# A change to a kernel

A Trainium2 kernel in raw Bass. Each change is traced through the code before it is run; then its result is given, and at the end why.

## The inputs

From the reference program:

~~~python
kernel_name = 'mk_conv_seq_d1_conv_nhwc768_1b4fcf'
_drawn_inputs = setup_inputs
def setup_inputs(seed: int = 0):
    np.random.seed(seed)
    _w = jnp.asarray
    def _rec_inputs():
        import jax
        import jax.numpy as jnp
        _gk = jax.random.key(seed)
        x = -4.65e-05 + 0.9999 * jax.random.normal(jax.random.fold_in(_gk, 1), (4, 128, 128, 768), jnp.float32)
        return x
    x = _rec_inputs()
    def _L0_conv_setup():
        import jax, jax.numpy as jnp
        import numpy as np
        HIDDEN = 768
        NUM_BLOCKS = 8
        BLOCK = HIDDEN // NUM_BLOCKS
        FACTOR = 1
        LAMBDA = 0.01
        SCALE = 0.02
        def _softshrink(v, lam):
            return jnp.sign(v) * jnp.maximum(jnp.abs(v) - lam, 0.0)
        key = jax.random.key(seed)
        k0, k1, k2, k3, k4 = jax.random.split(key, 5)
        B, H, W, C = (4, 128, 128, HIDDEN)
        x = jax.random.normal(k0, (B, H, W, C), dtype=jnp.float32)
        w1 = SCALE * jax.random.normal(k1, (2, NUM_BLOCKS, BLOCK, BLOCK * FACTOR), dtype=jnp.float32)
        b1 = SCALE * jax.random.normal(k2, (2, NUM_BLOCKS, BLOCK * FACTOR), dtype=jnp.float32)
        w2 = SCALE * jax.random.normal(k3, (2, NUM_BLOCKS, BLOCK * FACTOR, BLOCK), dtype=jnp.float32)
        b2 = SCALE * jax.random.normal(k4, (2, NUM_BLOCKS, BLOCK), dtype=jnp.float32)
        return {'x': x, 'w1': w1, 'b1': b1, 'w2': w2, 'b2': b2}
    _L0_conv_all = _L0_conv_setup()
    _L0_conv_in = {k: v for k, v in _L0_conv_all.items() if k in ('w1', 'b1', 'w2', 'b2', )}
    del _L0_conv_all
    return {
        "x": x,
        "L0_conv_w1": _L0_conv_in["w1"],
        "L0_conv_b1": _L0_conv_in["b1"],
        "L0_conv_w2": _L0_conv_in["w2"],
        "L0_conv_b2": _L0_conv_in["b2"],
    }
def setup_inputs(seed=0):
    import zlib
    import numpy as np
    out = dict(_drawn_inputs(seed))
    spreads = {}
    factors = {'L0_conv_b1': 8.0}
    for name, (base, spread) in spreads.items():
        noise = np.random.default_rng([zlib.crc32(name.encode()), seed]).standard_normal(out[name].shape)
        drawn = base * np.exp(spread * noise) if base else spread * noise
        out[name] = jnp.asarray(drawn.astype(out[name].dtype))
    for name, factor in factors.items():
        out[name] = (out[name] * factor).astype(out[name].dtype)
    return out
~~~

## The kernel

This version passes the check below.

~~~python
from contextlib import ExitStack
import numpy as np
import concourse.bass as bass
from concourse import mybir
F32 = mybir.dt.float32
F32R = mybir.dt.float32r
ALU = mybir.AluOpType
ACT = mybir.ActivationFunctionType
IMAGES, SIZE, HIDDEN, BLOCKS = 4, 128, 768, 8
BLOCK = HIDDEN // BLOCKS
UNITS = IMAGES * BLOCKS
HALF = SIZE // 2
LAMBDA = 0.01
FW_EVEN, FW_ODD, FH, IH, IH_FIRST, FLIP_RE, FLIP_IM, IW_COS, IW_SIN = (slice(SIZE * i, SIZE * (i + 1)) for i in range(9))
GROUPS = [(1, 2, 3, 4), (5, 6, 7, 8), (0, None, HALF, None)] + [tuple(range(k, k + 4)) for k in range(9, HALF - 3, 4)]
GROUPS += [(HALF - 3, HALF - 2, HALF - 1, None)]
NS = len(GROUPS)
REAL = 2
PITCH = SIZE + 4
TILE_ROWS = 3 * SIZE // 4
MIDDLE = TILE_ROWS // 2
THIRD = BLOCK // 3
SPREAD = SIZE // 4
A_ROWS = 4
NA = TILE_ROWS // A_ROWS
CHUNK = 4
NQ = BLOCK // CHUNK
RING = 4
BATCH = 2
LATE = 2
NF = NQ - LATE
F_SLOTS = [(0, HALF + 1), (HALF + 1, SIZE)]
PIECES = [(1, 11), (12, 23), (24, 35), (36, 47)]
NP = len(PIECES)
FOLD_ROWS = 6
NFOLD = 2 * NP
A_ORDER = [g for t in range(NP) for b in range(3) for g in ((t, b), (2 * NP - 1 - t, b))]
def group_rows(t, b):
    if t < NP:
        return [12 * t + 3 * i + b for i in range(A_ROWS)]
    return [j if j < TILE_ROWS else MIDDLE for j in (12 * t + 3 * i + 3 - b for i in range(A_ROWS))]
def group_slots(t, b):
    if t < NP:
        return 16 * t + 4 * b, 16 * t + 12
    if t < 2 * NP - 1:
        return 16 * t + 1 + 4 * b, 16 * t + 13
    return 16 * t + (4 * b if b else 1), 16 * t + 12
def image_row(j):
    return 4 * (j // 3) + (0, 1, 3)[j % 3]
def slot_rows():
    rows = [0] * SIZE
    for t, b in A_ORDER:
        own, spread = group_slots(t, b)
        for i, j in enumerate(group_rows(t, b)):
            rows[HALF if j == MIDDLE else own + i] = image_row(j)
            rows[spread + i] = 4 * (4 * t + i) + 2
    return rows
def sum_rows(b):
    own = [image_row(j) for j in range(TILE_ROWS)]
    spread = [4 * i + 2 for i in range(SPREAD)]
    last = spread[SPREAD // 2:]
    if b == 0:
        last = last[-1:] + last[:-1]
    return spread[:SPREAD // 2] + own + last
A_ACT = [at for at in range(NA) if at % 2 == 0 or at == NA - 3]
A_DVE = [at for at in range(NA) if at not in A_ACT]
EARLY = 18
INNER = (48, 81)
SEGMENTS = [(0, 0, BLOCK, 0, 0), (0, BLOCK, SIZE, 1, 0), (1, 0, HALF, 1, SIZE - BLOCK), (1, HALF, SIZE, 0, 0),
            (2, 0, BLOCK - HALF, 0, HALF), (2, BLOCK - HALF, SIZE, 1, 0)]
W2_COLUMNS = [tile * 2 * BLOCK for tile, *_ in SEGMENTS]
NEGATED = [(BLOCK, SIZE, 0), (0, HALF, 2 * BLOCK), (BLOCK - HALF, HALF, 4 * BLOCK), (HALF, SIZE, 4 * BLOCK)]
def constants():
    k = np.arange(SIZE)
    cos = np.cos(2 * np.pi * np.outer(k, k) / SIZE)
    sin = np.sin(2 * np.pi * np.outer(k, k) / SIZE)
    kw = np.arange(1, HALF)
    even, odd = np.zeros((SIZE, SIZE)), np.zeros((SIZE, SIZE))
    even[:, 0], even[:, 1] = cos[:, 0], cos[:, HALF]
    odd[:, -2], odd[:, -1] = cos[:, 0], cos[:, HALF]
    for w in kw:
        re = 4 * ((w - 1) // 2) + (w - 1) % 2
        im = re + (2 if w < HALF - 1 else 1)
        even[:, 2 + re], even[:, 2 + im] = cos[:, w], -sin[:, w]
        odd[:, re], odd[:, im] = sin[:, w], cos[:, w]
    fh = np.concatenate([cos[:HALF + 1], sin[HALF + 1:]])
    fh[[0, HALF]] /= 2
    ih = np.concatenate([cos[:, :HALF + 1], -sin[:, HALF + 1:]], axis=1)
    iw_cos, iw_sin = np.zeros((SIZE, SIZE)), np.zeros((SIZE, SIZE))
    iw_cos[-2], iw_cos[-1] = cos[0], cos[HALF]
    iw_sin[-2], iw_sin[-1] = -cos[0], -cos[HALF]
    iw_cos[0:-2:2], iw_cos[1:-2:2] = 2 * cos[kw], -2 * sin[kw]
    iw_sin[0:-2:2], iw_sin[1:-2:2] = -2 * sin[kw], -2 * cos[kw]
    flip = np.eye(SIZE)[(-k) % SIZE]
    scale = 1.0 / SIZE
    parts = [even * scale, odd * scale, fh[slot_rows()], ih[:, sum_rows(1)], ih[:, sum_rows(0)], (np.eye(SIZE) + flip) / 2, (np.eye(SIZE) - flip) / 2,
             iw_cos * scale, iw_sin * scale]
    return np.concatenate(parts, axis=1).astype(np.float32)
def fourier_mlp(nc, x, w1, b1, w2, b2, dft, out):
    with ExitStack() as ctx:
        def sb(name, shape, dtype=F32):
            return ctx.enter_context(nc.sbuf_tensor(name, shape, dtype))
        def sem(name):
            return ctx.enter_context(nc.semaphore(name))
        xs = [sb(f"x{i}", [SIZE, TILE_ROWS, SIZE]) for i in range(2)]
        spectrum = sb("spectrum", [SIZE, SIZE * PITCH])
        U = spectrum[:, :].rearrange("p (s j) -> p s j", j=PITCH)
        whole = [sb(f"whole{i}", [SIZE, 2, SIZE, 2]) for i in range(2)]
        halved = [sb(f"halved{i}", [SIZE, SIZE, 2]) for i in range(2)]
        mixed = [sb(f"mixed{i}", [SIZE, 2, 2, 2 * BLOCK]) for i in range(2)]
        hidden = [sb(f"hidden{i}", [SIZE, 2, 2, SIZE]) for i in range(2)]
        middle = [sb(f"middle{i}", [SIZE, 2, SIZE]) for i in range(2)]
        excess = sb("excess", [SIZE, BLOCK, 8])
        real_kw = sb("real_kw", [SIZE, BLOCK, 6])
        sums_high, sums_low = (sb(f"sums_{x}", [SIZE, RING, SIZE, CHUNK], F32R) for x in ("high", "low"))
        doubled = sb("doubled", [SIZE, FOLD_ROWS, SIZE])
        mats = sb("mats", [SIZE, 7 * SIZE])
        iw_high, iw_low = (sb(f"iw_{x}", [SIZE, 2, SIZE], F32R) for x in ("high", "low"))
        w1_whole = [sb(f"w1_whole{i}", [SIZE, 2, BLOCK]) for i in range(2)]
        w1_halved = [sb(f"w1_halved{i}", [SIZE, 2, BLOCK]) for i in range(2)]
        w2t = [sb(f"w2t{i}", [SIZE, 6 * BLOCK]) for i in range(2)]
        over = sb("over", [SIZE, 1])
        half = sb("half", [SIZE, 1])
        b1t = [sb(f"b1t{i}", [SIZE, 3]) for i in range(2)]
        b2_rows = [sb(f"b2_rows{i}", [SIZE, 2, BLOCK]) for i in range(2)]
        psum = ctx.enter_context(nc.psum_tensor("psum", [SIZE, 8, 512], F32))
        def bank(i, p=SIZE, n=512):
            return psum[0:p, i, 0:n]
        E_BANKS, F_BANKS = 3, [0, 1, 7]
        AHEAD = 2
        def bank_a(at):
            return bank(2 + at if at < AHEAD else (4, 7, 5, 6)[(at - AHEAD) % 4])
        def banks_b(s):
            return 6 if s == 1 else 0
        def bank_b(s, k):
            if s == 1:
                return bank_d(s)[:, 2 * k:2 * k + 2]
            return bank(banks_b(s) + k // 2)[:, (k % 2) * 2 * BLOCK:(k % 2 + 1) * 2 * BLOCK]
        def both_b(s, i=None):
            if s == 1:
                return psum[:, banks_b(s):banks_b(s) + 2, 4 * i * SIZE // 2:4 * (i + 1) * SIZE // 2].rearrange(
                    "p y (r n) -> p y r n", r=2)[:, :, :, 0:BLOCK]
            return psum[:, banks_b(s):banks_b(s) + 2, 0:4 * BLOCK].rearrange("p y (i o) -> p i y o", i=2)
        bank_c = bank(2).rearrange("p (y i h) -> p y i h", y=2, i=2)
        middle_c = bank(3, SIZE, 2 * SIZE).rearrange("p (i h) -> p i h", i=2)
        def bank_d(s):
            pair = psum[:, 4 + 2 * (s % 2):6 + 2 * (s % 2), :].rearrange("p y n -> p (y n)")
            return pair.rearrange("p (q n) -> p q n", q=8)[:, :, 0:BLOCK]
        def rows_d(s):
            return 8 if None not in GROUPS[s] else 6
        def parts_d(s):
            return bank_d(s).rearrange("p q c -> p c q")[:, :, 0:rows_d(s)]
        bank_flip = bank(0, SIZE, 2 * BLOCK).rearrange("p (k c) -> p k c", k=2)
        def bank_e(q):
            return bank(4 + q % E_BANKS).rearrange("p (c h) -> p h c", h=SIZE)
        def bank_f(q):
            return bank(F_BANKS[q % len(F_BANKS)] if q < NF else 2 + q - NF).rearrange("p (h c) -> p h c", c=CHUNK)
        def spread_sums(q):
            first = bank_f(q)[:, 0]
            return bass.AP(first.tensor, first.offset, [first.ap[0], [(SIZE - SPREAD // 2) * CHUNK, 2], [CHUNK, SPREAD // 2], [1, CHUNK]])
        def spread_part(t, q):
            b, c = divmod(q * CHUNK, THIRD)
            second = (MIDDLE, MIDDLE + 2, MIDDLE + 1)[b]
            first = t[:, b, BLOCK + c:BLOCK + c + CHUNK]
            return bass.AP(first.tensor, first.offset, [first.ap[0], [(second - b) * SIZE, 2], [3 * SIZE, SPREAD // 2], [1, CHUNK]])
        x_loaded = [[sem(f"x_loaded{i}_{p}") for p in range(NP)] for i in range(2)]
        half_set, x_halved = sem("half_set"), sem("x_halved")
        x_folded = [sem(f"x_folded{i}") for i in range(2)]
        x_stored = [[sem(f"x_stored{i}_{p}") for p in range(NP)] for i in range(2)]
        w_loaded = [sem(f"w_loaded{i}") for i in range(2)]
        W_LOADS = 7 + 3 * len(SEGMENTS) + 1
        W_SIGNS = 2 + len(NEGATED)
        mats_loaded, iw_loaded = sem("mats_loaded"), sem("iw_loaded")
        iw_split = sem("iw_split")
        padding_set = sem("padding_set")
        w_negated = sem("w_negated")
        middle_done = sem("middle_done")
        u_zeroed = sem("u_zeroed")
        early_gathered, first_halved = sem("early_gathered"), sem("first_halved")
        whole_gathered, halved_gathered = sem("whole_gathered"), sem("halved_gathered")
        a_done, act_copied, dve_copied = sem("a_done"), sem("act_copied"), sem("dve_copied")
        b_done, b_copied = sem("b_done"), sem("b_copied")
        c_done, relu_done = sem("c_done"), sem("relu_done")
        d_done, excess_done, shrunk = sem("d_done"), sem("excess_done"), sem("shrunk")
        seeded = sem("seeded")
        flip_done, flip_copied = sem("flip_done"), sem("flip_copied")
        e_done, high_copied, low_copied = sem("e_done"), sem("high_copied"), sem("low_copied")
        f_done, f_added, f_late_added = sem("f_done"), sem("f_added"), sem("f_late_added")
        pool_steps, dve_sums = sem("pool_steps"), sem("dve_sums")
        unfold_even, unfolded = sem("unfold_even"), sem("unfolded")
        block = ctx.enter_context(nc.Block())
        PAIRS = UNITS // 2
        UNROLL = 2
        PER_IMAGE = BLOCKS // 2
        def channels(m, par):
            return bass.ds((m % PER_IMAGE) * (2 * BLOCK) + par * BLOCK, BLOCK)
        def pixels(t, m, par):
            return t[m // PER_IMAGE].rearrange("h w c -> w h c")[:, :, channels(m, par)]
        def mirrored(t, lo, hi):
            return t[:, TILE_ROWS - hi:TILE_ROWS - lo + 1, :][:, ::-1, :]
        def transfers(t, view, p):
            r, j = 16 * p, 12 * p
            for k, step in enumerate((0, 1, 3)):
                yield t[:, j + k:j + 12:3, 0:BLOCK], view[:, r + step:r + 16:4]
            for b in range(3):
                yield t[:, j + b:j + 12:3, BLOCK:], view[:, r + 2:r + 16:4, b * THIRD:(b + 1) * THIRD]
            r, j, n = SIZE - 16 - r, TILE_ROWS - 12 - j, A_ROWS if p > 0 else A_ROWS - 1
            for k, step in ((1, 1), (2, 3)):
                yield t[:, j + k:j + 12:3, 0:BLOCK], view[:, r + step:r + 16:4]
            yield t[:, j + 3:j + 3 * n + 1:3, 0:BLOCK], view[:, r + 4:r + 4 * n + 1:4]
            for b in range(3):
                k = n if b == 0 else A_ROWS
                yield (t[:, j + 3 - b:j + 1 - b + 3 * k:3, BLOCK:],
                       view[:, r + 2:r + 4 * k:4, b * THIRD:(b + 1) * THIRD])
            if p == 0:
                yield t[:, MIDDLE, 0:BLOCK], view[:, HALF]
                yield t[:, MIDDLE, BLOCK:], view[:, SIZE - 2, 0:THIRD]
        TRANSFERS = [14] + [12] * (NP - 1)
        def columns(s):
            return [k for k, kw in enumerate(GROUPS[s]) if kw is not None]
        def first_parts(lo, hi):
            j = 2 + 2 * GROUPS[0][0]
            return U[:, lo:hi, j:j + 8].rearrange("p s (y c r) -> p c y s r", y=2, c=2)
        def pairs(s):
            return 1 if GROUPS[s][1] is None else 2
        def evict_views(g):
            (t, b), (own, spread) = g, group_slots(*g)
            j = 2 if t < NP else 4
            third = U[b * THIRD:(b + 1) * THIRD, spread:spread + A_ROWS, j:j + SIZE]
            if g == (2 * NP - 1, 0):
                return U[0:BLOCK, own:own + A_ROWS - 1, j:j + SIZE], U[0:BLOCK, HALF:HALF + 1, 2:SIZE + 2], third
            return U[0:BLOCK, own:own + A_ROWS, j:j + SIZE], third
        def load_w(engine, m, par):
            blk = (m % PER_IMAGE) * 2 + par
            def put(dst, src):
                engine.dma_start(dst, src).then_inc(w_loaded[par], 16)
            put(w1_whole[par][0:BLOCK], w1[:, blk].rearrange("r i o -> i r o"))
            for t, lo, rows in ((w1_whole, BLOCK, slice(HALF, BLOCK)), (w1_halved, 0, slice(0, HALF)),
                                (w1_halved, HALF, slice(0, HALF))):
                for half in range(2):
                    put(t[par][lo:lo + rows.stop - rows.start, half], w1[half ^ 1, blk, rows])
            for (tile, lo, hi, r, c), col in zip(SEGMENTS, W2_COLUMNS):
                rows = slice(c, c + hi - lo)
                for half in range(2):
                    put(w2t[par][lo:hi, col + half * BLOCK:col + (half + 1) * BLOCK], w2[half ^ r, blk, rows])
                with nc.allow_non_contiguous_dma(reason="a bias on each partition"):
                    put(b1t[par][lo:hi, tile:tile + 1], b1[r, blk, rows].unsqueeze(1))
            put(b2_rows[par][:, :, :], b2[:, blk].partition_broadcast(SIZE))
        @block.sync
        def _(sp):
            def load_piece(m, par, p):
                for tile, image in transfers(xs[par], pixels(x, m, par), p):
                    sp.dma_start(tile, image).then_inc(x_loaded[par][p], 16)
            def store_piece(m, par, p):
                sp.wait_ge(unfolded, (m * 2 + par) * NP + (p + 1))
                for tile, image in transfers(xs[par], pixels(out, m, par), p):
                    sp.dma_start(image, tile).then_inc(x_stored[par][p], 16)
            sp.dma_start(mats[:, :], dft[:, 0:7 * SIZE]).then_inc(mats_loaded, 16)
            sp.dma_start(excess[:, :, :].rearrange("p a b -> p (a b)")[:, 0:2 * SIZE],
                         dft[:, 7 * SIZE:]).then_inc(iw_loaded, 16)
            for p in range(NP):
                load_piece(0, 0, p)
            for p in range(NP):
                load_piece(0, 1, p)
            load_w(sp, 0, 1)
            with sp.Fori(0, PAIRS - 1) as m:
                for par in range(2):
                    for p in range(NP + 1):
                        if p < NP:
                            store_piece(m, par, p)
                        if p > 0:
                            sp.wait_ge(x_stored[par][p - 1], (m + 1) * (16 * TRANSFERS[p - 1]))
                            load_piece(m + 1, par, p - 1)
                        if p == 0:
                            load_w(sp, m + 1, par)
            for par in range(2):
                for p in range(NP):
                    store_piece(PAIRS - 1, par, p)
            for par in range(2):
                for p in range(NP):
                    sp.wait_ge(x_stored[par][p], PAIRS * (16 * TRANSFERS[p]))
        @block.gpsimd
        def _(pool):
            def fold(m, par):
                t = xs[par]
                steps = (m * 2 + par - 1) * (2 * NFOLD)
                for i in range(NFOLD):
                    lo, hi = max(i * FOLD_ROWS, 1), i * FOLD_ROWS + (FOLD_ROWS - 1)
                    if i % 2 == 0:
                        pool.wait_ge(x_loaded[par][i // 2], (m + 1) * (16 * TRANSFERS[i // 2]))
                    up, down, twice = t[:, lo:hi + 1, :], mirrored(t, lo, hi), doubled[:, 0:hi + 1 - lo]
                    if i > 0:
                        pool.wait_ge(x_folded[par], m * NFOLD + i)
                    else:
                        ends, odd, twice_odd = t[:, 0:MIDDLE + 1:MIDDLE, 0:BLOCK], t[:, MIDDLE, BLOCK:], doubled[:, FOLD_ROWS - 1, BLOCK:]
                        pool.tensor_tensor(ends, ends, ends, ALU.add)
                        pool.tensor_tensor(twice_odd, odd, odd, ALU.add)
                        pool.tensor_tensor(t[:, 0, BLOCK:], t[:, 0, BLOCK:], odd, ALU.add)
                    pool.tensor_tensor(twice, down, down, ALU.add).then_inc(pool_steps, 1)
                    pool.tensor_tensor(up, up, down, ALU.add).then_inc(pool_steps, 1)
                    pool.wait_ge(pool_steps, steps + 2 * (i + 1))
                    if i == 0:
                        pool.tensor_tensor(odd, t[:, 0, BLOCK:], twice_odd, ALU.subtract)
                    pool.tensor_tensor(down, up, twice, ALU.subtract).then_inc(x_folded[par], 1)
            def halve(n, par):
                part = xs[par][:, :, BLOCK:]
                pool.wait_ge(first_halved, n + 1)
                pool.tensor_tensor(part, part, half[:, :].unsqueeze(2).broadcast_to([SIZE, TILE_ROWS, THIRD]),
                                   ALU.mult).then_inc(x_halved, 1)
            pool.memset(half[:, :], 0.5).then_inc(half_set, 1)
            pool.wait_ge(half_set, 1)
            halve(0, 0)
            fold(0, 1)
            with pool.Fori(1, PAIRS) as m:
                for par in range(2):
                    pool.wait_ge(x_folded[1 - par], (m + par) * NFOLD)
                    halve(m * 2 + par - 1, 1 - par)
                    fold(m, par)
            halve(UNITS - 1, 1)
        @block.scalar
        def _(act):
            def gather(s):
                w, h, first = whole[s % 2], halved[s % 2], GROUPS[s][0]
                if s == REAL:
                    re, im = (U[:, :, j:j + 2].rearrange("p s k -> p k s") for j in (2, SIZE + 2))
                    act.activation(w[0:BLOCK, :, :, 0], re[0:BLOCK], ACT.Copy)
                    act.activation(w[BLOCK:SIZE, :, :, 0], im[HALF:BLOCK], ACT.Copy).then_inc(whole_gathered, 1)
                    act.activation(h[0:HALF, :, 0], im[0:HALF, 0], ACT.Copy)
                    act.activation(h[HALF:SIZE, :, 0], im[0:HALF, 1], ACT.Copy).then_inc(halved_gathered, 1)
                    return
                j = 2 + 2 * first
                if s == 0:
                    act.activation(w[0:BLOCK, :, slice(*INNER)], first_parts(*INNER)[0:BLOCK, 0], ACT.Copy).then_inc(whole_gathered, 1)
                    return
                if GROUPS[s][3] is None:
                    act.activation(w[0:BLOCK, 0], U[0:BLOCK, :, j:j + 2], ACT.Copy)
                    act.activation(w[BLOCK:SIZE, 0], U[HALF:BLOCK, :, j + 2:j + 4], ACT.Copy)
                    act.activation(w[0:BLOCK, 1, :, 0], U[0:BLOCK, :, j + 4], ACT.Copy)
                    act.activation(w[BLOCK:SIZE, 1, :, 0], U[HALF:BLOCK, :, j + 5], ACT.Copy).then_inc(whole_gathered, 1)
                    act.activation(h[0:HALF], U[0:HALF, :, j + 2:j + 4], ACT.Copy)
                    act.activation(h[HALF:SIZE, :, 0], U[0:HALF, :, j + 5], ACT.Copy).then_inc(halved_gathered, 1)
                    return
                parts = U[:, :, j:j + 8].rearrange("p s (y c r) -> p c y s r", y=2, c=2)
                act.activation(w[0:BLOCK], parts[0:BLOCK, 0], ACT.Copy)
                act.activation(w[BLOCK:SIZE], parts[HALF:BLOCK, 1], ACT.Copy).then_inc(whole_gathered, 1)
                act.activation(h[0:HALF], parts[0:HALF, 1, 0], ACT.Copy)
                act.activation(h[HALF:SIZE], parts[0:HALF, 1, 1], ACT.Copy).then_inc(halved_gathered, 1)
            def forward(n):
                for at in A_ACT:
                    act.wait_ge(a_done, n * NA + (at + 1))
                    src = bank_a(at).rearrange("p (s j) -> p s j", s=A_ROWS)
                    rows, third = evict_views(A_ORDER[at])
                    act.activation(rows, src[0:BLOCK], ACT.Copy)
                    act.activation(third, src[BLOCK:], ACT.Copy).then_inc(act_copied, 1)
            def layers(m, par, n):
                act.wait_ge(u_zeroed, n + 2)
                act.wait_ge(act_copied, (n + 1) * len(A_ACT))
                act.wait_ge(dve_copied, (n + 1) * len(A_DVE))
                gather(0)
                act.wait_ge(w_loaded[par], (m + 1) * W_LOADS * 16)
                for s in range(NS + 2):
                    if s + 1 < NS:
                        if s >= 1:
                            act.wait_ge(b_done, n * NS + s)
                        gather(s + 1)
                    for stage in ("sums", "tiles") if s < NS else ("tiles", "sums"):
                        if stage == "sums" and s >= 2:
                            t = s - 2
                            act.wait_ge(d_done, n * NS + (t + 1))
                            if t >= 1:
                                act.wait_ge(shrunk, n * NS + t)
                            act.activation(excess[:, :, 0:rows_d(t)], parts_d(t), ACT.Relu,
                                           bias=over[:, 0:1]).then_inc(excess_done, 1)
                        if stage == "tiles" and 1 <= s <= NS:
                            t = s - 1
                            act.wait_ge(c_done, n * NS + (t + 1))
                            tiles = hidden[t % 2]
                            act.activation(tiles[:, 0, 0:pairs(t)], bank_c[:, 0, 0:pairs(t)], ACT.Relu,
                                           bias=b1t[par][:, 0:1]).then_inc(relu_done, 1)
                            k = pairs(t) if None not in GROUPS[t] else 1
                            act.activation(tiles[:, 1, 0:k], bank_c[:, 1, 0:k], ACT.Relu,
                                           bias=b1t[par][:, 2:3]).then_inc(relu_done, 1)
                act.wait_ge(flip_done, n + 1)
                act.activation(U[:, 0:BLOCK, SIZE + 2:].rearrange("p c k -> p k c"), bank_flip,
                               ACT.Copy).then_inc(flip_copied, 1)
            def inverse(n):
                for q in range(NQ):
                    act.wait_ge(e_done, n * NQ + (q + 1))
                    act.activation(sums_high[:, q % RING], bank_e(q), ACT.Copy).then_inc(high_copied, 1)
            def body(loop, unit, last=False):
                m, par = loop * UNROLL + (unit + 1) // 2, (unit + 1) % 2
                n = m * 2 + par
                inverse(n - 1)
                forward(n)
                layers(m, par, n)
            load_w(act, 0, 0)
            forward(0)
            layers(0, 0, 0)
            with act.Fori(0, PAIRS // UNROLL - 1) as loop:
                for unit in range(2 * UNROLL):
                    body(loop, unit)
            for unit in range(2 * UNROLL - 1):
                body(PAIRS // UNROLL - 1, unit, last=unit == 2 * UNROLL - 2)
            inverse(UNITS - 1)
        @block.vector
        def _(dve):
            dve.memset(over[:, :], -LAMBDA).then_inc(padding_set, 1)
            iw = excess[:, :, :].rearrange("p a b -> p (a b)")[:, 0:2 * SIZE].rearrange("p (a b) -> p a b", a=2)
            dve.wait_ge(iw_loaded, 16)
            dve.tensor_copy(iw_high[:, :, :], iw).then_inc(iw_split, 1)
            dve.wait_ge(iw_split, 1)
            dve.tensor_tensor(iw_low[:, :, :], iw, iw_high[:, :, :], ALU.subtract).then_inc(iw_split, 1)
            t = xs[0]
            for i, (lo, hi) in enumerate(PIECES):
                up, down = t[:, lo:hi + 1, :], mirrored(t, lo, hi)
                dve.wait_ge(x_loaded[0][i], 16 * TRANSFERS[i])
                if i == 0:
                    ends, odd = t[:, 0:MIDDLE + 1:MIDDLE, 0:BLOCK], t[:, MIDDLE, BLOCK:]
                    dve.tensor_tensor(ends, ends, ends, ALU.add)
                    dve.tensor_tensor(t[:, 0, BLOCK:], t[:, 0, BLOCK:], odd, ALU.add)
                dve.tensor_tensor(up, up, down, ALU.add).then_inc(dve_sums, 1)
                dve.wait_ge(dve_sums, i + 1)
                if i == 0:
                    dve.scalar_tensor_tensor(odd, odd, -2.0, t[:, 0, BLOCK:], op0=ALU.mult, op1=ALU.add)
                dve.scalar_tensor_tensor(down, down, -2.0, up, op0=ALU.mult, op1=ALU.add).then_inc(x_folded[0], 2)
            dve.memset(U[0:BLOCK, HALF + 1:SIZE, 2:4], 0.0).then_inc(u_zeroed, 1)
            def unfold_step(n, par, k):
                x_unit, (lo, hi) = xs[par], PIECES[k // 2]
                up, down = x_unit[:, lo:hi + 1, :], mirrored(x_unit, lo, hi)
                if k == 0:
                    dve.wait_ge(f_added, n * NF + NF)
                    dve.wait_ge(f_late_added, n * LATE + LATE)
                even, odd = x_unit[:, 0, BLOCK:], x_unit[:, MIDDLE, BLOCK:]
                if k % 2 == 0:
                    if k == 0:
                        dve.tensor_tensor(even, even, odd, ALU.add)
                    dve.tensor_tensor(up, up, down, ALU.add).then_inc(unfold_even, 1)
                else:
                    dve.wait_ge(unfold_even, n * NP + (k // 2 + 1))
                    if k == 1:
                        dve.scalar_tensor_tensor(odd, odd, -2.0, even, op0=ALU.mult, op1=ALU.add)
                    dve.scalar_tensor_tensor(down, down, -2.0, up, op0=ALU.mult, op1=ALU.add).then_inc(unfolded, 1)
            def prepare_step(m, par, k):
                if k == 0:
                    dve.wait_ge(w_loaded[par], (m + 1) * W_LOADS * 16)
                if k < 2:
                    part = (w1_whole[par][BLOCK:SIZE, 0], w1_halved[par][:, 0])[k]
                    dve.tensor_scalar(part, part, -1.0, None, ALU.mult).then_inc(w_negated, 1)
                else:
                    lo, hi, col = NEGATED[k - 2]
                    part = w2t[par][lo:hi, col:col + BLOCK]
                    dve.tensor_scalar(part, part, -1.0, None, ALU.mult).then_inc(w_negated, 1)
            def forward(n):
                dve.memset(U[0:BLOCK, 0:HALF + 1, SIZE + 2:SIZE + 4], 0.0).then_inc(u_zeroed, 1)
                for at in A_DVE:
                    dve.wait_ge(a_done, n * NA + (at + 1))
                    src = bank_a(at).rearrange("p (s j) -> p s j", s=A_ROWS)
                    views = evict_views(A_ORDER[at])
                    if len(views) == 3:
                        dve.tensor_copy(views[0], src[0:BLOCK, 0:A_ROWS - 1])
                        dve.tensor_copy(views[1], src[0:BLOCK, A_ROWS - 1:])
                    else:
                        dve.tensor_copy(views[0], src[0:BLOCK])
                    dve.tensor_copy(views[-1], src[BLOCK:]).then_inc(dve_copied, 1)
                    if at in (EARLY - 1, EARLY + 1):
                        dve.wait_ge(act_copied, n * len(A_ACT) + EARLY // 2)
                        dve.wait_ge(dve_copied, n * len(A_DVE) + EARLY // 2)
                        lo, hi = (0, INNER[0]) if at < EARLY else (INNER[1], SIZE)
                        parts = first_parts(lo, hi)
                        dve.tensor_copy(whole[0][0:BLOCK, :, lo:hi], parts[0:BLOCK, 0])
                        dve.tensor_copy(whole[0][BLOCK:SIZE, :, lo:hi], parts[HALF:BLOCK, 1]).then_inc(early_gathered, 1)
                        for y in range(2):
                            dve.tensor_copy(halved[0][y * HALF:(y + 1) * HALF, lo:hi], parts[0:HALF, 1, y])
                dve.wait_ge(act_copied, (n + 1) * len(A_ACT))
                dve.wait_ge(dve_copied, (n + 1) * len(A_DVE))
                parts = first_parts(*INNER)
                dve.tensor_copy(whole[0][BLOCK:SIZE, :, slice(*INNER)], parts[HALF:BLOCK, 1]).then_inc(early_gathered, 1)
                dve.tensor_copy(halved[0][0:HALF, slice(*INNER)], parts[0:HALF, 1, 0])
                dve.tensor_copy(halved[0][HALF:SIZE, slice(*INNER)], parts[0:HALF, 1, 1]).then_inc(first_halved, 1)
            def layers(m, par, n, first, last):
                for s in range(NS + 2):
                    if s < NS:
                        k = pairs(s)
                        dve.wait_ge(b_done, n * NS + (s + 1))
                        if s == 1:
                            for i in range(2):
                                flat = mixed[s % 2][:, i].rearrange("p y (r o) -> p y r o", r=2)
                                copied = dve.tensor_copy(flat, both_b(s, i))
                        else:
                            copied = dve.tensor_copy(mixed[s % 2][:, 0:k], both_b(s)[:, 0:k])
                        copied.then_inc(b_copied, 1)
                    for stage in ("sums", "tiles") if s < NS else ("tiles", "sums"):
                        if stage == "sums" and s >= 2:
                            t, rows = s - 2, rows_d(s - 2)
                            j = 2 + 2 * GROUPS[t][0]
                            dst = real_kw[:, :, :] if t == REAL else U[:, 0:BLOCK, j:j + rows]
                            dve.wait_ge(excess_done, n * NS + (t + 1))
                            dve.scalar_tensor_tensor(dst, parts_d(t), LAMBDA, excess[:, :, 0:rows], op0=ALU.add,
                                                     op1=ALU.min).then_inc(shrunk, 1)
                        if stage == "tiles" and 1 <= s <= NS:
                            t = s - 1
                            dve.wait_ge(c_done, n * NS + (t + 1))
                            dve.tensor_scalar(middle[t % 2][:, 0:pairs(t)], middle_c[:, 0:pairs(t)], b1t[par][:, 1:2], 0.0,
                                              ALU.add, ALU.max).then_inc(middle_done, 1)
                    if s < NS:
                        k = rows_d(s) // 2
                        if s == 1:
                            dve.wait_ge(b_copied, n * NS + 2)
                        elif s >= 2:
                            dve.wait_ge(shrunk, n * NS + (s - 1))
                        dve.tensor_copy(bank_d(s).rearrange("p (k r) c -> p k r c", r=2)[:, 0:k],
                                        b2_rows[par][:, :, :].unsqueeze(1).broadcast_to([SIZE, k, 2, BLOCK])).then_inc(seeded, 1)
                    if 2 <= s < 2 + 2 * NP and not first:
                        unfold_step(n - 1, 1 - par, s - 2)
                    if 2 + 2 * NP <= s < 2 + 2 * NP + W_SIGNS and not last:
                        prepare_step(m + par, 1 - par, s - 2 - 2 * NP)
            def add(par, n, q):
                x_unit = xs[par]
                dve.wait_ge(f_done, n * NQ + (q + 1))
                part = x_unit[:, :, q * CHUNK:(q + 1) * CHUNK]
                dve.scalar_tensor_tensor(part, part, 0.5, bank_f(q)[:, SPREAD // 2:SIZE - SPREAD // 2], op0=ALU.mult, op1=ALU.add)
                part = spread_part(x_unit, q)
                if q == 0:
                    dve.wait_ge(x_halved, n + 1)
                dve.tensor_tensor(part, part, spread_sums(q), ALU.add).then_inc(f_added if q < NF else f_late_added, 1)
            def inverse(par, n):
                for batch in range(0, NQ, BATCH):
                    for q in range(batch, batch + BATCH):
                        dve.wait_ge(high_copied, n * NQ + (q + 1))
                        dve.tensor_tensor(sums_low[:, q % RING], bank_e(q), sums_high[:, q % RING],
                                          ALU.subtract).then_inc(low_copied, 1)
                    for q in range(batch - BATCH, batch):
                        if q >= 0:
                            add(par, n, q)
            def forward_next(n, m, par):
                forward(n)
                for q in range(NF, NQ):
                    add(1 - par, n - 1, q)
            def body(loop, unit, last=False):
                m, par = loop * UNROLL + (unit + 1) // 2, (unit + 1) % 2
                n = m * 2 + par
                inverse(1 - par, n - 1)
                forward_next(n, m, par)
                layers(m, par, n, False, last)
            forward(0)
            for k in range(W_SIGNS):
                prepare_step(0, 0, k)
            layers(0, 0, 0, True, False)
            with dve.Fori(0, PAIRS // UNROLL - 1) as loop:
                for unit in range(2 * UNROLL):
                    body(loop, unit)
            for unit in range(2 * UNROLL - 1):
                body(PAIRS // UNROLL - 1, unit, last=unit == 2 * UNROLL - 2)
            inverse(1, UNITS - 1)
            for q in range(NF, NQ):
                add(1, UNITS - 1, q)
            for k in range(2 * NP):
                unfold_step(UNITS - 1, 1, k)
        @block.tensor
        def _(pe):
            def mat(columns):
                return mats[:, columns]
            def stage_a(m, par, n, first, end, end_of=None):
                for at, g in list(enumerate(A_ORDER))[first:end]:
                    if at % (NA // NP) == 0:
                        pe.wait_ge(x_folded[par], m * NFOLD + 2 * (at // (NA // NP) + 1))
                    if at >= AHEAD + 4:
                        if at % 2 == 0:
                            pe.wait_ge(act_copied, n * len(A_ACT) + (at // 2 - 1))
                        else:
                            pe.wait_ge(dve_copied, n * len(A_DVE) + (at // 2 - 1))
                    elif end_of is not None and at == AHEAD + 1:
                        pe.wait_ge(f_added, end_of * NF + (NF - 1))
                    elif end_of is not None and at >= AHEAD:
                        pe.wait_ge(low_copied, end_of * NQ + (NQ - 2 if at == AHEAD else NQ + at - AHEAD - 3))
                    for i, j in enumerate(group_rows(*g)):
                        last = pe.matmul(bank_a(at)[:, i * SIZE:(i + 1) * SIZE], xs[par][:, j, :],
                                         mat(FW_EVEN if g[0] < NP else FW_ODD), start=i == 0, stop=True, skip_group_check=True)
                        if j == MIDDLE:
                            last = pe.matmul(bank_a(at)[0:BLOCK, i * SIZE:(i + 1) * SIZE], xs[par][:, j, 0:BLOCK],
                                             mat(FW_EVEN), start=True, stop=True)
                    last.then_inc(a_done, 1)
            def stage_b_whole(par, n, s):
                if s == 0:
                    pe.wait_ge(w_negated, (n + 1) * W_SIGNS)
                    pe.wait_ge(f_added, n * NF)
                    pe.wait_ge(early_gathered, (n + 1) * 3)
                elif s >= 2:
                    pe.wait_ge(b_copied, n * NS + (s if s > 2 else 1))
                pe.wait_ge(whole_gathered, n * NS + (s + 1))
                for k in columns(s):
                    pe.matmul(bank_b(s, k), whole[s % 2][:, k // 2, :, k % 2], w1_whole[par][:, :, :].rearrange("p r o -> p (r o)"),
                              start=k % 2 == 0, stop=False, skip_group_check=True)
            def stage_b_halved(par, n, s):
                if s == 0:
                    pe.wait_ge(first_halved, n + 1)
                else:
                    pe.wait_ge(halved_gathered, n * (NS - 1) + s)
                for i in range(2):
                    for y in range(2):
                        if i + 2 * y in columns(s):
                            rows = slice(y * HALF, (y + 1) * HALF)
                            last = pe.matmul(bank_b(s, i + 2 * y), halved[s % 2][rows, :, i],
                                             w1_halved[par][rows, :, :].rearrange("p r o -> p (r o)"),
                                             start=False, stop=True, skip_group_check=True)
                last.then_inc(b_done, 1)
            def stage_c(n, s):
                pe.wait_ge(b_copied, n * NS + (s + 1))
                if s == 0:
                    pe.wait_ge(f_late_added, n * LATE)
                if s >= 1:
                    pe.wait_ge(relu_done, n * (2 * NS) + 2 * s)
                    pe.wait_ge(middle_done, n * NS + s)
                for i in range(pairs(s)):
                    flat = mixed[s % 2][:, i].rearrange("p y o -> p (y o)")
                    out = [bank_c[:, 0, i], middle_c[:, i], bank_c[:, 1, i]]
                    for tile in range(3 if i + 2 in columns(s) else 2):
                        last = pe.matmul(out[tile], flat[:, tile * SIZE:(tile + 1) * SIZE], mat(FH), start=True, stop=True)
                last.then_inc(c_done, 1)
            def sums_d(s, k):
                return bank_d(s)[:, 2 * k:2 * k + 2]
            def w2_tile(par, rows, tile):
                return w2t[par][rows, tile * 2 * BLOCK:(tile + 1) * 2 * BLOCK].rearrange("p (r c) -> p r c", r=2)
            def stage_d_outer(par, n, s):
                pe.wait_ge(relu_done, n * (2 * NS) + (2 * s + 1))
                pe.wait_ge(seeded, n * NS + (s + 1))
                for k in columns(s):
                    if k == 2:
                        pe.wait_ge(relu_done, n * (2 * NS) + (2 * s + 2))
                    pe.matmul(sums_d(s, k), hidden[s % 2][:, k // 2, k % 2], w2_tile(par, slice(0, SIZE), 2 * (k // 2)),
                              start=False, stop=False, skip_group_check=True)
            def stage_d_middle(par, n, s):
                pe.wait_ge(middle_done, n * NS + (s + 1))
                for i in range(2):
                    for y in range(2):
                        if i + 2 * y in columns(s):
                            rows = slice(y * HALF, (y + 1) * HALF)
                            last = pe.matmul(sums_d(s, i + 2 * y), middle[s % 2][rows, i], w2_tile(par, rows, 1),
                                             start=False, stop=True, skip_group_check=True)
                last.then_inc(d_done, 1)
            def flip(n):
                pe.wait_ge(b_copied, n * NS + NS)
                pe.wait_ge(shrunk, n * NS + (REAL + 1))
                pe.matmul(bank_flip, mat(FLIP_RE), real_kw[:, :, 0::4].rearrange("p c k -> p k c"), start=True, stop=False)
                pe.matmul(bank_flip, mat(FLIP_IM), real_kw[:, :, 1::4].rearrange("p c k -> p k c"), start=False, stop=True).then_inc(flip_done, 1)
            def stage_e(n, q):
                if q == 0:
                    pe.wait_ge(shrunk, n * NS + NS)
                    pe.wait_ge(flip_copied, n + 1)
                if q >= E_BANKS:
                    pe.wait_ge(low_copied, n * NQ + (q - E_BANKS + 1))
                for i in range(CHUNK):
                    last = pe.matmul(bank_e(q)[:, :, i], U[:, q * CHUNK + i, 4:], mat(IH_FIRST if q * CHUNK < THIRD else IH), start=True, stop=True)
                last.then_inc(e_done, 1)
            def stage_f(n, q):
                pe.wait_ge(low_copied, n * NQ + (q + 1))
                if len(F_BANKS) <= q < NF:
                    pe.wait_ge(f_added, n * NF + (q - len(F_BANKS) + 1))
                for j, (lo, hi) in enumerate(F_SLOTS):
                    high, low, out = sums_high[:, q % RING, lo:hi], sums_low[:, q % RING, lo:hi], bank_f(q)[:, lo:hi]
                    pe.matmul(out, iw_high[:, j], high, start=True, stop=False)
                    pe.matmul(out, iw_high[:, j], low, start=False, stop=False)
                    last = pe.matmul(out, iw_low[:, j], high, start=False, stop=True)
                last.then_inc(f_done, 1)
            def layers(par, n):
                for s in range(NS + 2):
                    if s < NS:
                        stage_b_whole(par, n, s)
                    if s == NS:
                        flip(n)
                        stage_c(n, NS - 1)
                    if s >= 2:
                        stage_d_outer(par, n, s - 2)
                        stage_d_middle(par, n, s - 2)
                    if s < NS:
                        stage_b_halved(par, n, s)
                    if 1 <= s < NS:
                        stage_c(n, s - 1)
            def inverse(n):
                for batch in range(0, NQ, BATCH):
                    for q in range(batch, batch + BATCH):
                        stage_e(n, q)
                    for q in range(batch - BATCH, batch):
                        if q >= 0:
                            stage_f(n, q)
            def late(n):
                for q in range(NF, NQ):
                    stage_f(n, q)
            def body(loop, unit):
                m, par = loop * UNROLL + unit // 2, unit % 2
                n = m * 2 + par
                layers(par, n)
                stage_a(m + par, 1 - par, n + 1, 0, AHEAD)
                inverse(n)
                stage_a(m + par, 1 - par, n + 1, AHEAD, NA, end_of=n)
                late(n)
            pe.wait_ge(iw_split, 2)
            pe.wait_ge(mats_loaded, 16)
            pe.wait_ge(padding_set, 1)
            stage_a(0, 0, 0, 0, NA)
            with pe.Fori(0, PAIRS // UNROLL - 1) as loop:
                for unit in range(2 * UNROLL):
                    body(loop, unit)
            for unit in range(2 * UNROLL - 1):
                body(PAIRS // UNROLL - 1, unit)
            layers(1, UNITS - 1)
            inverse(UNITS - 1)
            late(UNITS - 1)
INPUTS = ["x", "L0_conv_w1", "L0_conv_b1", "L0_conv_w2", "L0_conv_b2"]
def kernel(**inputs):
    import concourse.bacc as bacc
    from concourse.bass_utils import run_bass_kernel_spmd
    nc = bacc.Bacc("TRN2", target_bir_lowering=False, num_devices=1, dynamic_dma_scratch_size=1024)
    arrays = {name: np.ascontiguousarray(inputs[name]) for name in INPUTS}
    arrays["dft"] = constants()
    args = [nc.dram_tensor(name, a.shape, F32, kind="ExternalInput").ap() for name, a in arrays.items()]
    out = nc.dram_tensor("out", arrays["x"].shape, F32, kind="ExternalOutput").ap()
    fourier_mlp(nc, *args, out)
    result = run_bass_kernel_spmd(nc, [arrays], core_ids=[0])
    return result.results[0]["out"]
~~~

## The check

Each version is built for the chip and then run in the instruction-level simulator with its race detector on. The run must end, and the outputs must be finite and agree with the reference within bounds. A version can fail by a data race, a semaphore race, a deadlock, NaN or inf, wrong values, a read of memory that it has not written, or a refusal by the build. The simulator fills memory that was never written with NaN and refuses most reads of bytes that still belong to an earlier tile.

## Change 1, to the kernel above

~~~diff
--- before.py
+++ after.py
@@ -410,8 +410,8 @@
             dve.tensor_copy(iw_high[:, :, :], iw).then_inc(iw_split, 1)
             dve.wait_ge(iw_split, 1)
             dve.tensor_tensor(iw_low[:, :, :], iw, iw_high[:, :, :], ALU.subtract).then_inc(iw_split, 1)
-            t = xs[0]
-            for i, (lo, hi) in enumerate(PIECES):
+            def fold_first(i):
+                t, (lo, hi) = xs[0], PIECES[i]
                 up, down = t[:, lo:hi + 1, :], mirrored(t, lo, hi)
                 dve.wait_ge(x_loaded[0][i], 16 * TRANSFERS[i])
                 if i == 0:
@@ -450,9 +450,10 @@
                     lo, hi, col = NEGATED[k - 2]
                     part = w2t[par][lo:hi, col:col + BLOCK]
                     dve.tensor_scalar(part, part, -1.0, None, ALU.mult).then_inc(w_negated, 1)
-            def forward(n):
-                dve.memset(U[0:BLOCK, 0:HALF + 1, SIZE + 2:SIZE + 4], 0.0).then_inc(u_zeroed, 1)
-                for at in A_DVE:
+            def forward(n, first=0, end=NA):
+                if first == 0:
+                    dve.memset(U[0:BLOCK, 0:HALF + 1, SIZE + 2:SIZE + 4], 0.0).then_inc(u_zeroed, 1)
+                for at in [at for at in A_DVE if first <= at < end]:
                     dve.wait_ge(a_done, n * NA + (at + 1))
                     src = bank_a(at).rearrange("p (s j) -> p s j", s=A_ROWS)
                     views = evict_views(A_ORDER[at])
@@ -471,6 +472,8 @@
                         dve.tensor_copy(whole[0][BLOCK:SIZE, :, lo:hi], parts[HALF:BLOCK, 1]).then_inc(early_gathered, 1)
                         for y in range(2):
                             dve.tensor_copy(halved[0][y * HALF:(y + 1) * HALF, lo:hi], parts[0:HALF, 1, y])
+                if end < NA:
+                    return
                 dve.wait_ge(act_copied, (n + 1) * len(A_ACT))
                 dve.wait_ge(dve_copied, (n + 1) * len(A_DVE))
                 parts = first_parts(*INNER)
@@ -542,9 +545,16 @@
                 inverse(1 - par, n - 1)
                 forward_next(n, m, par)
                 layers(m, par, n, False, last)
-            forward(0)
+            fold_first(0)
+            forward(0, 0, 4)
+            fold_first(1)
+            forward(0, 4, 10)
             for k in range(W_SIGNS):
                 prepare_step(0, 0, k)
+            fold_first(2)
+            forward(0, 10, 18)
+            fold_first(3)
+            forward(0, 18)
             layers(0, 0, 0, True, False)
             with dve.Fori(0, PAIRS // UNROLL - 1) as loop:
                 for unit in range(2 * UNROLL):
~~~

### Trace

1. The diff, in order.
 - Hunk 1: the loop `for i, (lo, hi) in enumerate(PIECES)` becomes `def fold_first(i)`. It touches `xs[0]`, `x_loaded[0]`, `dve_sums` and `x_folded[0]`. The memset of `U[0:BLOCK, HALF + 1:SIZE, 2:4]` stays at the outer indentation, so it now runs before any fold.
 - Hunk 2: `forward` gains `first` and `end`. The memset of columns 130:132 runs only when `first == 0`, and the `A_DVE` list is filtered.
 - Hunk 3: an early `return` when `end < NA` skips the final waits and the INNER gathers.
 - Hunk 4: the start-up sequence becomes fold 0, forward 0..3, fold 1, forward 4..9, the weight signs, fold 2, forward 10..17, fold 3, forward 18..23, `layers`.

2. Names in `fold_first`. It binds `t`, `lo`, `hi`, `up`, `down`, `ends` and `odd` itself. Does later vector code read the removed outer `t`? `layers` sets `t = s - 2` before each use, and `add`, `unfold_step` and `prepare_step` use `xs[par]` through their own names. The `i` in `dve.wait_ge(dve_sums, i + 1)` is now the parameter. Calls 0, 1, 2, 3 come in that order, each adding 1, so the waits are for 1, 2, 3, 4 as each sum is issued. Every name resolves.

3. The moved memset. It writes slots 65..127, columns 2:4, partitions 0:96. Evictions with `t < NP` write columns 2:130 but reach only slots up to 63; the one-row view at `HALF` is slot 64; groups with `t >= NP` use `j = 4`, so columns 4:132 of slots from 65 up. Nothing overlaps columns 2:4 of slots 65..127. `u_zeroed` becomes 1 here and 2 in `forward(0, 0, 4)`. ScalarE's `act.wait_ge(u_zeroed, n + 2)` for n = 0 needs 2, and both increments come from VectorE. In the loop `forward(n)` has `first=0`, so one increment per unit continues as before. The segments with first = 4, 10 and 18 add none.

4. Which tiles each segment evicts. `A_ACT` is the even values plus 21, so `A_DVE` is 1, 3, 5, 7, 9, 11, 13, 15, 17, 19, 23. The segments take {1, 3}, {5, 7, 9}, {11, 13, 15, 17}, {19, 23}. All eleven appear once, in ascending order, so `dve_copied` has the same meaning at each count.

5. Does a segment wait for a tile whose fold comes later on the same queue? TensorE waits when `at % 6 == 0` on `x_folded[0]` reaching 2, 4, 6, 8 at tiles 0, 6, 12, 18.
 - Segment 1's last wait is `a_done >= 4`: tiles 0..3 need 2, which fold 0 gives.
 - Segment 2: tile 5 needs `a_done` 6, still piece 0; tiles 7 and 9 need 8 and 10, hence `x_folded` 4, given by folds 0 and 1.
 - Segment 3: tile 11 needs 12, still piece 1; tile 17 needs 18, hence 6, given by fold 2.
 - Segment 4: tile 19 needs 20, hence 8, given by fold 3.
 Every needed fold is earlier in VectorE's program.

6. PSUM reuse over the same path. Tiles 0 and 1 use banks 2 and 3, then 4, 7, 5, 6 rotate. Tile 7 reuses bank 7 of tile 3 and waits `dve_copied >= 2`, met by segment 1. Tile 9 (bank 6, from tile 5) waits for 3; tile 11 waits for 4, given by tile 7. Tile 13 waits for 5 (tile 9), all before fold 2. Tile 21 reuses bank 6 of tile 17 and waits for 9; tile 23 reuses tile 19's bank 7 and waits for 10. Even tiles wait on ScalarE, whose `forward` depends only on `a_done`: tile 6 needs `act_copied >= 2`, from tiles 0 and 2. TensorE waits at tile 12 while VectorE is in the signs, but nothing there waits on TensorE.

7. Can the signs block mid-stream? `prepare_step(0, 0, 0)` waits `w_loaded[0]` for 26 * 16. ScalarE issues `load_w(act, 0, 0)` before its `forward(0)`, and `put` carries no wait. The puts count 1 + 6 + 18 + 1 = 26. So the wait ends whatever TensorE does. The eight signs bring `w_negated` to 8 before `layers`, and `stage_b_whole` asks for `(n + 1) * W_SIGNS` = 8. No other unit writes those weights in this span: the loads of parity 0 for m = 1 follow `store_piece`, which waits on `unfolded`.

8. Folds now run while TensorE reads `xs[0]`. Are any bytes shared? Fold 1 touches rows 12..23 and 73..84; fold 2 touches 24..35 and 61..72; fold 3 touches 36..47 and 49..60. Tiles 0..5 read rows 0..11, 85..95 and 48. Group (7, 0) gives 87, 90, 93 and 48; row 48 is changed by fold 0 alone. Tiles 6..11 read 12..23 and 73..84: group (6, 0) starts at 72 + 3 = 75, and group (6, 2) starts at 73. Each fold's rows are therefore read only after its own `x_folded` increment, attached to the last write of that fold. Inside a fold, the read of `up` after its sum is held by the `dve_sums` wait.

9. The early gathers. Tile 17 lies in segment 3 (17 < 18), so its branch runs before fold 3. It waits `act_copied >= 9` (even tiles 0..16) and `dve_copied >= 9` (odd tiles 1..17). It reads slots 0..47, which t = 0..2 fill in tiles 0..17. Tile 19 lies in segment 4 and reads slots 81..127, filled by t = 5..7, also in tiles 0..17. Both counts cover the bytes read. ScalarE meets 9 without needing fold 3: its tile 16 is piece 2.

10. The early return. Ends of 4, 10 and 18 return; `forward(0, 18)` has end 24 and runs the tail, with `act_copied` 13 and `dve_copied` 11 awaited. `early_gathered` therefore totals 3 and `first_halved` 1 for n = 0, as `stage_b_whole` and the pool's `halve(0, 0)` ask. A second tail never occurs, so no count is too high. The pool touches `xs[0]` only after `first_halved`, by which time all four folds are done.

11. VectorE neighbours. The Trainium skill's VectorE page warns of a hang after an instruction whose two SBUF inputs start in different quadrants, and says program order alone does not make a same-engine read safe. The folds' two inputs both start at partition 0; the signs take a single tensor. New neighbours read `xs`, PSUM, or weights, none written by the instruction just before them. The gathers of `U` sit behind semaphore waits.

12. Weighing. No fault was met. The riskiest new access is fold 1, 2 or 3 writing `xs[0]` while TensorE multiplies earlier rows; `pe.wait_ge(x_folded[par], m * NFOLD + 2 * (at // (NA // NP) + 1))` and the disjoint rows close it. The deadlock question closes on the segment bounds 4, 10, 18. The forecast is a pass.

Verdict before the run: it passes the check (chance of passing: 94 in 100).

### Result

The version passed the check.

## Why change 1 passed

A near version deadlocked:

~~~text
DeadlockException: Deadlock detected!
simulate(): machine quiescent with 26 timeline(s) still parked — deadlock:
  core 0 I-1510: parked on SemWait { wait: SyncWait { sync_type: semaphore, id: 130, ant_name: Some("first_halved"), wait_mode: sem_ge_imm, wait_value: Some(1), wait_reg: None }, receive_overhead_ns: 35 }
  core 0 I-16597: parked on SemWait { wait: SyncWait { sync_type: semaphore, id: 155, ant_name: Some("unfolded"), wait_mode: sem_ge_reg, wait_value: None, wait_reg: Some("SP_tmp_189") }, receive_overhead_ns: 0 }
[cut]
~~~

From that version to this one:

~~~diff
--- before.py
+++ after.py
@@ -549,11 +549,11 @@
             forward(0, 0, 4)
             fold_first(1)
-            forward(0, 4, 12)
+            forward(0, 4, 10)
             for k in range(W_SIGNS):
                 prepare_step(0, 0, k)
             fold_first(2)
-            forward(0, 12, 20)
+            forward(0, 10, 18)
             fold_first(3)
-            forward(0, 20)
+            forward(0, 18)
             layers(0, 0, 0, True, False)
             with dve.Fori(0, PAIRS // UNROLL - 1) as loop:
~~~

The easiest place to break is the interleaving on VectorE's in-order queue. A segment of `forward` must not await a tile whose fold comes later in the same program. TensorE holds tiles 0, 6, 12 and 18 with `pe.wait_ge(x_folded[par], m * NFOLD + 2 * (at // (NA // NP) + 1))`, for 2, 4, 6 and 8; each `fold_first` adds 2. The line that keeps this right is `forward(0, 10, 18)`: its last VectorE tile is 17, which needs `a_done` 18 and so only folds 0 to 2. Tile 19 comes after `fold_first(3)`.

The near version has `forward(0, 12, 20)` before `fold_first(3)`. That segment includes tile 19, whose `dve.wait_ge(a_done, n * NA + (at + 1))` needs 20. TensorE cannot start tile 18 until `x_folded[0]` is 8, which only `fold_first(3)` brings, behind that wait. By the code, this is the cycle.

The printed part of the message names neither of the two waits. It shows downstream ones: `first_halved` at 1, which the Pool's `halve(0, 0)` needs, and `unfolded` on the store side. Both fit VectorE never reaching the tail of `forward`. The bound 12 in `forward(0, 4, 12)` is harmless, since tile 11 still belongs to piece 1. The rule comes from the code.

On a chip. No chip run of this version is shown, and a pass in the simulator leaves that open.

The trace in hindsight. Step 5 decided it: it recounts awaited tiles of each segment against the folds already issued, and "tile 17 needs 18, hence 6, given by fold 2" is exactly the margin that the near version loses.

Step 7 is false in a number: "The eight signs bring `w_negated` to 8 before `layers`, and `stage_b_whole` asks for `(n + 1) * W_SIGNS` = 8". `NEGATED` has four entries, so `W_SIGNS` is 2 + 4 = 6, and both counts are 6. The conclusion stands because the loop runs over the same constant.

Step 2 slips in two details: the "tiles" stage of `layers` sets `t = s - 1`, and `prepare_step` works on the weight tiles, not on `xs[par]`. No later vector code reads the removed `t` all the same. Steps 8 and 12 call the overlap of folds 1 to 3 with TensorE's reads of `xs[0]` new, but before the change the first fold's `x_folded[0]` increment already let tile 0 start while VectorE went on to the next folds.

The recounted banks, slots, rows and copy counts of the other steps hold. The pass settles the doubts about the weight signs in mid-stream and the early gathers in the simulator only.

To carry over. When producer steps are interleaved with segments of a consumer loop on one in-order queue, take each segment's last awaited index, follow it through the other engine's wait to the producer count it needs, and check that this count is issued earlier on the queue.
